# A change to a kernel

A Trainium2 kernel in raw Bass. Each change is traced through the code before it is run; then its result is given, and at the end why.

## The inputs

From the reference program:

~~~python
kernel_name = 'mk_vit_tower_d1_tok_img4096_r4_0de3b4'
~~~

The reference program's inputs, by name, type and shape:

~~~text
x: float32 [64, 128, 64, 2]
L0_tok_log_dt: float32 [128]
L0_tok_B: float32 [128, 64, 2]
L0_tok_inv_A_real: float32 [128, 64]
L0_tok_A_imag: float32 [128, 64]
L0_attn_wq: float32 [1024, 1024]
L0_attn_wk: float32 [256, 1024]
L0_attn_wv: float32 [256, 1024]
L0_attn_wo: float32 [1024, 1024]
L0_ffn_W_base: float32 [1024, 1024]
L0_ffn_b_base: float32 [1024]
L0_ffn_lora_A: float32 [16, 8, 1024]
L0_ffn_lora_B: float32 [16, 1024, 8]
L0_ffn_router_W: float32 [16, 1024]
L0_ffn_router_b: float32 [16]
L0_ffn_domain_prior: float32 [16]
L0_ffn_active: int32 [4]
~~~

## The kernel

This version passes the check below. Parts that the changes do not touch are left out, as marked.

~~~python
import math
from contextlib import ExitStack
import concourse.bass as bass
import numpy as np
from concourse import mybir
P = 128
ALU = mybir.AluOpType
ACT = mybir.ActivationFunctionType
AX_X = mybir.AxisListType.X
F32 = mybir.dt.float32
F16 = mybir.dt.float16
I32 = mybir.dt.int32
CB, T, NS, D = 64, 128, 64, 1024
L0 = 256
L1 = D // L0
CH = 8
NCH = T // CH
HQ, HKV, HD = 32, 8, 32
GR = HQ // HKV
KC = D // P
NQKV = (HQ + 2 * HKV) * HD
NQ, NO = NQKV // P, D // P
NE, NA, R = 16, 4, 8
AR = NA * R + NA
ROUND = 12582912.0
TURN = 6.2831850
# ... lines 27 to 31 left out
C_ID, C_Q, C_L0, C_MASK, C_COS, C_SIN, C_E = 0, 128, 129, 385, 513, 545, 577
# ... lines 33 to 35 left out
C_ALL = C_ONE + 1
def constants():
    c = np.zeros((P, C_ALL), np.float32)
    c[:, C_ID:C_ID + P] = np.eye(P)
    c[0::2, C_Q] = 0.25
    c[:, C_L0:C_L0 + L0] = np.arange(L0)[None, :]
    c[:, C_MASK:C_MASK + T] = np.where(np.arange(T)[None, :] <= np.arange(T)[:, None], 0.0, NEG)
    inv = (1.0 / np.float32(10000.0) ** (np.arange(0, HD, 2, dtype=np.float32) / HD)).astype(np.float32)
    ang = (np.arange(T, dtype=np.float32)[:, None] * inv[None, :]).astype(np.float32)
    cos, sin = np.cos(ang.astype(np.float64)), np.sin(ang.astype(np.float64))
    c[:, C_COS:C_COS + HD] = np.concatenate([cos, cos], 1).astype(np.float32) * LSHIFT
    c[:, C_SIN:C_SIN + HD] = np.concatenate([-sin, sin], 1).astype(np.float32) * LSHIFT
    c[0:NE, C_E] = np.arange(NE)
    c[:, C_DR:C_DR + R] = (np.arange(P)[:, None] % R) == np.arange(R)[None, :]
    c[:, C_OWN] = np.arange(P) // R
    c[:, C_ONE] = 1
    return c
def token_kernel(nc, sem, x, log_dt, b_re_im, inv_a, a_imag, const, ident, w, tok_h):
    with ExitStack() as ctx:
        def sb(name, shape, dt=F32):
            return ctx.enter_context(nc.sbuf_tensor(name, shape, dt))
        def pb(name, shape, dt=F32):
            return ctx.enter_context(nc.psum_tensor(name, shape, dt))
        ldt = sb("ldt", [P, 1])
        iar = sb("iar", [P, NS])
        aim = sb("aim", [P, NS])
        bri = sb("bri", [P, NS, 2])
        dt = sb("dt", [P, 1])
        ear = sb("ear", [P, NS])
        re = sb("re", [P, NS])
        turns = sb("turns", [P, 8, NS])
        whole = sb("whole", [P, 8, NS])
        sines = whole
        e0 = sb("e0", [P, NS])
        th = sb("th", [P, NS])
# ... lines 71 to 80 stand in the diff
        tab = sb("tab", [P, NT, P])
        tabc = sb("tabc", [P, 2, NT, CH])
# ... lines 83 to 93 stand in the diff
        ct2 = pb("ct2", [P, 2, CH, CB])
        kps = [pb(f"kps{i}", [P, 2, L0]) for i in range(4)]
        tps = [ct1, ct2]
        s_tabin = sem("tables_loaded")
        s_xin = [sem(f"x_loaded{i}") for i in range(2)]
        s_kst = w["k_stored"]
        s_at = sem("act_table_step")
        s_dt = sem("dve_table_step")
        s_whole = sem("table_whole_turns")
        s_tabh = sem("tables_ready")
        s_tt = sem("tables_turned")
        s_tev = sem("tables_copied")
# ... lines 106 to 120 stand in the diff
        s_kev = sem("k_copied")
        x_v = x.rearrange("c (j e) n r -> e c j (n r)", e=2)
        out_v = tok_h.rearrange("c h (q e l) -> e c h q l", e=2, l=L0)
        def chunks(eng, body):
            body(-1, 1)
            body(0, 0)
            body(1, 1)
            with eng.Fori(1, NCH // 2 - 2) as pair:
                body(pair * 2, 0)
                body(pair * 2 + 1, 1)
            for ch in range(NCH - 4, NCH):
                body(ch, ch % 2)
        def exists(ch):
            return not isinstance(ch, int) or 0 <= ch < NCH
        def by_step(c):
            return c.unsqueeze(2).to_broadcast([P, CH, L1, CB])
        def by_column(row, r):
            return tabc[:, r, row:row + L1].rearrange("p m h -> p h m").unsqueeze(3).to_broadcast([P, CH, L1, CB])
        block = ctx.enter_context(nc.Block())
        @block.sync
        def _(sp):
            sp.dma_start(const[:, :], ident).then_inc(s_tabin, 16)
            sp.dma_start(ldt[:, :], log_dt.rearrange("(h a) -> h a", a=1)).then_inc(s_tabin, 16)
            sp.dma_start(iar[:, :], inv_a).then_inc(s_tabin, 16)
            sp.dma_start(aim[:, :], a_imag).then_inc(s_tabin, 16)
            sp.dma_start(bri[:, :, :], b_re_im).then_inc(s_tabin, 16)
            def load_x(ch, r):
                for e in range(2):
                    sp.dma_start(xc[e * CB:(e + 1) * CB, r],
                                 x_v[e, :, bass.ds(ch * (CH // 2), CH // 2), :]).then_inc(s_xin[r], 16)
            load_x(0, 0)
            load_x(1, 1)
            at = 0
            for name in ("wq", "wk", "wv"):
# ... lines 155 to 172 stand in the diff
                pool.wait_ge(s_xin[r], (ch - r) * 16 + 32)
                if exists(ch - 2):
                    pool.wait_ge(s_ct, ch - 1)
                for a in range(2):
                    ins = nc.gpsimd.tensor_tensor(xs[:, r, :, :, a], xc[:, r, :, :, 1 - a],
                                                  const[:, C_ONE:C_ONE + 1].unsqueeze(1).to_broadcast([P, CH // 2, NS]), ALU.mult)
                ins.then_inc(s_swap, 1)
            def body(ch, r):
                if not exists(ch):
# ... lines 182 to 200 stand in the diff
                                           bass.bass_isa.ReduceOp.max).then_inc(w["s_all"], 1)
        @block.scalar
        def _(act):
            def step(ins):
                ins.then_inc(s_at, 1)
            act.wait_ge(s_tabin, 80)
            step(nc.scalar.activation(dt[:, :], ldt[:, :], ACT.Exp))
            step(nc.scalar.activation(ear[:, :], iar[:, :], ACT.Exp))
            act.wait_ge(s_dt, 1)
            step(nc.scalar.activation(e0[:, :], re[:, :], ACT.Exp))
# ... lines 211 to 228 stand in the diff
                    if exists(ch - 1):
                        act.wait_ge(s_kp, ch * CH)
                    for h in range(CH):
                        ins = nc.scalar.activation(v[:, nxt, h], const[:, C_L0:C_L0 + L0], ACT.Exp,
                                                   scale=tabc[:, nxt, NT - 2, h:h + 1])
# ... lines 234 to 260 stand in the diff
            def step(ins):
                n[0] += 1
                ins.then_inc(s_dt, 1)
                dve.wait_ge(s_dt, n[0])
            V = nc.vector
# ... lines 266 to 271 stand in the diff
            for m in range(1, L1):
                step(TS(turns[:, 2 * m], turns[:, 0], float(m * L0), None, ALU.mult))
                step(TS(turns[:, 2 * m + 1], turns[:, 0], float(m * L0), 0.25, ALU.mult, ALU.add))
            step(TS(tab_c[:, 0, NT - 1], turns[:, 0], 1.0, None, ALU.mult))
            TS(whole[:, :, :], turns[:, :, :], ROUND, -ROUND, ALU.add, ALU.add).then_inc(s_whole, 1)
            dve.wait_ge(s_whole, 1)
            step(TT(turns[:, :, :], turns[:, :, :], whole[:, :, :], ALU.subtract))
            dve.wait_ge(s_at, 8)
            t = [tmp[:, i] for i in range(18)]
            sin1, sinh = sines[:, 0], sines[:, 1]
            step(STT(t[0], sinh, -2.0, sinh, ALU.mult, ALU.mult))
            step(STT(t[1], e0[:, :], 1.0, th[:, :], ALU.add, ALU.mult))
            step(STT(t[2], t[0], 1.0, t[1], ALU.add, ALU.mult))
            step(TT(t[3], t[2], t[0], ALU.add))
            step(TT(t[4], e0[:, :], sin1, ALU.mult))
            step(TT(t[5], ear[:, :], ear[:, :], ALU.mult))
            step(TT(t[6], aim[:, :], aim[:, :], ALU.mult))
            step(TT(t[7], t[5], t[6], ALU.add))
            step(V.reciprocal(t[8], t[7]))
            step(TT(t[9], t[4], aim[:, :], ALU.mult))
            step(TT(t[10], t[3], ear[:, :], ALU.mult))
            step(TT(t[11], t[9], t[10], ALU.subtract))
            step(TT(t[12], t[3], aim[:, :], ALU.mult))
            step(TT(t[13], t[4], ear[:, :], ALU.mult))
            step(TT(t[14], t[12], t[13], ALU.add))
            step(TT(t[15], t[11], t[8], ALU.mult))
            step(TT(t[16], t[14], t[8], ALU.mult))
            br, bi = bri[:, :, 0], bri[:, :, 1]
            step(STT(t[0], t[15], 2.0, br, ALU.mult, ALU.mult))
            step(STT(t[1], t[16], 2.0, bi, ALU.mult, ALU.mult))
            step(TT(gre[:, 0], t[0], t[1], ALU.add))
            step(STT(t[2], t[15], 2.0, bi, ALU.mult, ALU.mult))
            step(STT(t[3], t[16], 2.0, br, ALU.mult, ALU.mult))
            step(TT(gim[:, 0], t[2], t[3], ALU.subtract))
            sc = sines[:, 2:2 * L1].rearrange("p (m a) n -> p a m n", a=2)
            step(TT(wim[:, :], wmag[:, :], sc[:, 0], ALU.mult))
            step(TT(wre[:, :], wmag[:, :], sc[:, 1], ALU.mult))
            g0r = gre[:, 0:1].to_broadcast([P, L1 - 1, NS])
            g0i = gim[:, 0:1].to_broadcast([P, L1 - 1, NS])
            step(TT(mix[:, 0], g0r, wre[:, :], ALU.mult))
            step(TT(mix[:, 1], g0i, wim[:, :], ALU.mult))
            step(TT(gre[:, 1:L1], mix[:, 0], mix[:, 1], ALU.subtract))
            step(TT(mix[:, 2], g0r, wim[:, :], ALU.mult))
            step(TT(mix[:, 3], g0i, wre[:, :], ALU.mult))
            step(TT(gim[:, 1:L1], mix[:, 2], mix[:, 3], ALU.add))
            step(V.tensor_copy(tab_c[:, 0, 0:L1], gre[:, :]))
            step(TS(tab_c[:, 1, 0:L1], gre[:, :], -1.0, None, ALU.mult))
            step(TS(tab_c[:, 0, L1:2 * L1], gim[:, :], -1.0, None, ALU.mult))
            step(TS(tab_c[:, 1, L1:2 * L1], gim[:, :], -1.0, None, ALU.mult))
            step(V.tensor_copy(tab_c[:, 0, NT - 2], re[:, :]))
            step(V.tensor_copy(tab_c[:, 1, NT - 2], re[:, :]))
            V.tensor_copy(tab_c[:, 1, NT - 1], tab_c[:, 0, NT - 1]).then_inc(s_tabh, 1)
            dve.wait_ge(s_tev, 2)
            def body(ch, r):
                nxt = 1 - r
# ... lines 327 to 343 stand in the diff
                    TT(v[:, r], v[:, r], u[:, r], ALU.mult).then_inc(s_v, 1)
# ... lines 345 to 352 stand in the diff
                    n_part = NQ * D // NCH
                    V.tensor_reduce(part_max[:, bass.ds(ch, 1)],
                                    w["raw_a"][:, :, :].rearrange("p i k -> p (i k)")[:, bass.ds(ch * n_part, n_part)],
                                    AX_X, ALU.max, apply_absolute_value=True).then_inc(s_part, 1)
            chunks(dve, body)
            dve.wait_ge(s_part, NCH)
            V.tensor_reduce(w["mx"][:, 0:1], part_max[:, :], AX_X, ALU.max).then_inc(w["s_mx"], 1)
        @block.tensor
        def _(pe):
            idt = const[:, C_ID:C_ID + P]
            pe.wait_ge(s_tabh, 1)
            for i in range(NT):
                half = NT // 2
                ps = tps[i // half][:, :, :, :].rearrange("p r a b -> p (r a b)")
                ins = nc.tensor.transpose(ps[:, i % half * P:(i % half + 1) * P], tab_h[:, i], idt)
                if i % half == half - 1:
                    ins.then_inc(s_tt, 1)
            pe.wait_ge(s_tev, 2)
# ... lines 371 to 399 stand in the diff
    with ExitStack() as ctx:
        def sb(name, shape, dt=F32):
            return ctx.enter_context(nc.sbuf_tensor(name, shape, dt))
        def pb(name, shape, dt=F32):
            return ctx.enter_context(nc.psum_tensor(name, shape, dt))
        const, id16, scal, minus_half = keep["const"], keep["id16"], keep["scal"], keep["minus_half"]
        raw_a, raw_b = w["raw_a"], w["raw_b"]
        spare = keep["b_lo"][:, :, :].rearrange("p c n -> p (c n)").bitcast(F32).rearrange("p (i n) -> p i n", i=4)
        la, rw, lbt = spare[:, 0], spare[0:NE, 1], spare[:, 2]
        lb = spare[:, 3].rearrange("p (c e r) -> p c e r", c=KC, e=NE)
        acti = sb("acti", [P, NA], I32)
        actf = sb("actf", [P, NA])
        hot = sb("hot", [NE, NA])
        own = sb("own", [P, NA])
        sel = sb("sel", [P, 4, NA, R])
        prb = sb("prb", [NE, 2])
        prw = sb("prw", [NE, 2, P])
        prs = sb("prs", [P, NA])
        mx, mxa = w["mx"], w["mxa"]
        ring = [pb(f"wt{i}", [P, 4, P]) for i in range(4)]
        ps_ar = pb("ps_ar", [P, KC, AR])
        ps_b = pb("ps_b", [P, 2, 512])
        ps_p = pb("ps_p", [P, 2, NA])
        s_in = [w["qkv_in"], w["wo_in"], sem("w_base_loaded"), sem("lora_b_loaded")]
        s_small = sem("small_weights_loaded")
        s_hot = sem("one_hots_step")
        s_sel = sem("selection_ready")
        s_all = w["s_all"]
        s_lmx = sem("later_maxima_by_partition")
        s_sc = sem("scale_step")
        s_pr = sem("priors_step")
        s_scal = [sem(f"scales_ready{i}") for i in range(4)]
        s_wt = sem("weights_turned")
        s_whi = sem("weights_high")
# ... lines 434 to 441 left out
        for i in range(NO):
            for a in range(2):
                jobs.append((raw_b, i, a, "o"))
# ... lines 445 to 451 left out
        def _(sp):
            for done in w["k_stored"]:
                sp.wait_ge(done, T // 8 * 32)
            sp.dma_start(la[:, :], w["lora_a"].rearrange("e r k -> (e r) k")).then_inc(s_small, 16)
            sp.dma_start(rw[:, :], w["router_w"]).then_inc(s_small, 16)
            sp.dma_start(acti[:, :], w["active"].rearrange("(o a) -> o a", o=1).to_broadcast([P, NA])).then_inc(s_small, 16)
            sp.dma_start(prb[:, 0:1], w["prior"].rearrange("(e o) -> e o", o=1)).then_inc(s_small, 16)
            sp.dma_start(prb[:, 1:2], w["router_b"].rearrange("(e o) -> e o", o=1)).then_inc(s_small, 16)
            sp.dma_start(keep["bias"][:, :], w["b_base"].rearrange("(o n) -> o n", o=1).to_broadcast([P, D])).then_inc(s_small, 16)
            for c in range(KC):
                sp.dma_start(lb[:, c], w["lora_b"][:, c * P:(c + 1) * P, :].rearrange("e o r -> o e r")).then_inc(s_in[3], 16)
            half = NO // 2
            for i in range(2):
                sp.wait_ge(s_wt, 2 * half * (i + 1))
                sp.dma_start(raw_a[:, i * half:(i + 1) * half],
                             w["wb"][i * half * P:(i + 1) * half * P].rearrange("(i p) k -> p i k", p=P)).then_inc(s_in[2], 16)
        @block.gpsimd
        def _(pool):
            nc.gpsimd.memset(minus_half[:, :], -0.5)
            nc.gpsimd.memset(keep["shift"][:, :], LSHIFT).then_inc(s_cst, 1)
            for i in (1, 2):
                pool.wait_ge(s_lmx, i)
                nc.gpsimd.partition_all_reduce(mxa[:, i:i + 1], mx[:, i:i + 1], P, bass.bass_isa.ReduceOp.max).then_inc(s_all, 1)
            pool.wait_ge(s_lmx, 4)
            nc.gpsimd.partition_all_reduce(mxa[:, 3:5], mx[:, 3:5], P, bass.bass_isa.ReduceOp.max).then_inc(s_all, 1)
        @block.scalar
        def _(act):
            nc.scalar.activation(id16[:, :], const[:, C_ID:C_ID + P], ACT.Copy).then_inc(s_cst, 1)
            def high(j):
# ... lines 481 to 484 left out
                nc.scalar.activation(keep[name + "_hi"][:, 4 * a:4 * a + 4, i * P:(i + 1) * P], ring[j % 4][:, :, :],
                                     ACT.Copy, scale=scal[:, S_QKV + TENSOR[name]:S_QKV + TENSOR[name] + 1]).then_inc(s_whi, 1)
# ... lines 487 to 489 left out
            nc.scalar.activation(lbt[:, :], ps_b[:, :, :].rearrange("p a b -> p (a b)"), ACT.Copy).then_inc(s_lbt, 1)
# ... lines 491 to 496 left out
            nc.scalar.activation(keep["lbs"][:, :], ps_b[:, :, :].rearrange("p a b -> p (a b)"), ACT.Copy,
                                 scale=scal[:, S_LB:S_LB + 1]).then_inc(s_lbt, 1)
            nc.scalar.activation(keep["ar_hi"][:, :, :], ps_ar[:, :, :], ACT.Copy,
                                 scale=scal[:, S_AR:S_AR + 1]).then_inc(s_lbt, 1)
# ... lines 501 to 503 left out
        def _(dve):
            V = nc.vector
            TS, TT, STT = V.tensor_scalar, V.tensor_tensor, V.scalar_tensor_tensor
# ... lines 507 to 519 left out
            def powers(c0, c1):
                m, p, s = mxa[:, c0:c1], scal[:, P_QKV + c0:P_QKV + c1], scal[:, c0:c1]
                scale_step(TS(m, m, 2.0 ** -20, None, ALU.max))
                scale_step(TS(p.bitcast(I32), m.bitcast(I32), 0x7F800000, None, ALU.bitwise_and))
                scale_step(TS(s.bitcast(I32), p.bitcast(I32), -1.0, float((127 + 14 + 127) << 23), ALU.mult, ALU.add))
            def col(i):
                return scal[:, i:i + 1]
            def low(j):
# ... lines 528 to 530 left out
                STT(keep[name + "_lo"][cut], ring[j % 4][:, :, :], col(S_QKV + TENSOR[name]), keep[name + "_hi"][cut],
                    ALU.mult, ALU.subtract).then_inc(s_wlo, 1)
            dve.wait_ge(s_all, 1)
            powers(0, 1)
            scale_step(TT(col(U_SC), col(P_QKV), col(P_QKV), ALU.mult))
            TS(col(U_SC), col(U_SC), -1.0 / math.sqrt(HD) / 64.0, None, ALU.mult).then_inc(s_scal[0], 1)
# ... lines 537 to 540 left out
            hot_step(TS(hot[:, :], actf[0:NE, :], const[0:NE, C_E:C_E + 1], None, ALU.is_equal))
            hot_step(TS(own[:, :], actf[:, :], const[:, C_OWN:C_OWN + 1], None, ALU.is_equal))
            for i in range(4):
                hot_step(TT(sel[:, i], own[:, :].unsqueeze(2).to_broadcast([P, NA, R]),
                            const[:, C_DR:C_DR + R].unsqueeze(1).to_broadcast([P, NA, R]), ALU.mult))
            for i in range(2):
                ins = TS(prw[:, i], const[0:NE, C_L0:C_L0 + P], 0.0, prb[:, i:i + 1], ALU.mult, ALU.add)
            ins.then_inc(s_sel, 1)
            dve.wait_ge(s_in[1], 16 * HQ)
            absmax(1, raw_b[:, :, :])
# ... lines 551 to 554 left out
            STT(col(U_O), col(P_QKV), 2.0 ** -17, col(P_O), ALU.mult, ALU.mult).then_inc(s_scal[1], 1)
            dve.wait_ge(s_ps, 1)
            TS(prs[:, :], ps_p[:, 0], 1e-12, None, ALU.add).then_inc(s_pr, 1)
# ... lines 558 to 570 left out
            TS(col(U_B), col(P_B), 2.0 ** -14 / XS, None, ALU.mult).then_inc(s_scal[2], 1)
            powers(3, 5)
            scale_step(TS(col(U_AR), col(P_AR), 2.0 ** -14 / XS, None, ALU.mult))
            STT(col(U_L), col(P_AR), SCALING * 2.0 ** -17, col(P_LB), ALU.mult, ALU.mult).then_inc(s_scal[3], 1)
            dve.wait_ge(s_pr, 2)
            TT(keep["lp"][:, :], prs[:, :], ps_p[:, 1], ALU.add)
            dve.wait_ge(s_lbt, 4)
            for i in (1, 3):
                rows = slice(32 * i, 32 * i + 32)
                STT(keep["lbs"][rows, :], ps_b[rows].rearrange("p a b -> p (a b)"), scal[rows, S_LB:S_LB + 1],
                    keep["lbs"][rows, :], ALU.mult, ALU.subtract)
            STT(keep["ar_lo"][:, :, :], ps_ar[:, :, :], col(S_AR), keep["ar_hi"][:, :, :], ALU.mult, ALU.subtract)
# ... lines 583 to 585 left out
        def _(pe):
            idt = const[:, C_ID:C_ID + P]
            def turn(j):
                raw, i, a, name = jobs[j]
                if i == 0 and a == 0:
                    pe.wait_ge(s_in[TENSOR[name]], {"qkv": 48, "o": 16 * HQ, "b": 32}[name])
# ... lines 592 to 621 left out
def tower(nc, sem, tok_h, keep, out):
    with ExitStack() as ctx:
        def sb(name, shape, dt=F32):
            return ctx.enter_context(nc.sbuf_tensor(name, shape, dt))
        def pb(name, shape, dt=F32):
            return ctx.enter_context(nc.psum_tensor(name, shape, dt))
        const, id16, scal, minus_half, shift = (keep[k] for k in ("const", "id16", "scal", "minus_half", "shift"))
# ... lines 629 to 636 left out
        rope_a = sb("rope_a", [P, 2, 16, HD])
        rope_b = sb("rope_b", [P, 2, 16, HD])
        heads = sb("heads", [P, 5, 8, P], F16)
        stack = sb("stack", [P, 5, 8, P], F16)
        v_next = sb("v_next", [P, HKV * HD])
        v_cur = sb("v_cur", [P, HKV * HD])
        marks = sb("marks", [P, 4])
        masked = sb("masked", [P, 2, GR, T])
        negmax = sb("negmax", [P, 2, GR])
        probs = sb("probs", [P, 2, GR, T])
        sums = sb("sums", [P, 2, GR])
        rsum = sb("rsum", [P, 2, GR])
        probs_t = sb("probs_t", [P, 4, GR * T])
        at_hi = sb("at_hi", [P, 2, GR, T], F16)
        at_lo = sb("at_lo", [P, 2, GR, T], F16)
# ... lines 652 to 669 left out
        score = [pb(f"score{i}", [P, GR, T]) for i in range(2)]
        turned = pb("turned", [P, GR, T])
        pv = pb("pv", [P, GR, T])
# ... lines 673 to 711 left out
        s_z = sem("z_scaled")
# ... lines 713 to 717 left out
        s_v = sem("v_taken")
# ... lines 719 to 726 left out
        def turns(eng, turn):
            for b in range(-2, 3):
                turn(b, b >= 0, b >= -1, True, b >= 1, b >= 2)
            with eng.Fori(3, CB - 2) as b:
                turn(b, True, True, True, True, True)
            for b in range(CB - 2, CB + 2):
                turn(b, b < CB, b < CB - 1, False, b <= CB, True)
        def some(n):
            return not isinstance(n, int) or n > 0
# ... lines 736 to 740 left out
        def _(sp):
            def turn(b, attention, qkv, norm, rest, finish):
                if norm:
                    await_(sp, s_xn, b + 2)
                    sp.dma_start(hin[:, :], tok_h[bass.ds(b + 2, 1)].rearrange("o t k -> (o t) k")).then_inc(s_hin, 16)
                if finish:
                    sp.wait_ge(s_lev, (b - 1) * 2)
                    sp.dma_start(out[bass.ds(b - 2, 1)].rearrange("o t k -> (o t) k"), r[:, :]).then_inc(s_out, 16)
                if attention:
                    await_(sp, s_wev, b * 2)
                    sp.dma_start(hres[:, :], tok_h[bass.ds(b, 1)].rearrange("o t k -> (o t) k")).then_inc(s_hres, 16)
            turns(sp, turn)
            sp.wait_ge(s_out, CB * 16)
        @block.gpsimd
        def _(pool):
            def turn(b, attention, qkv, norm, rest, finish):
                def normalise(u):
# ... lines 758 to 760 left out
                    nc.gpsimd.tensor_tensor(p, p, rsum[:, u % 2].unsqueeze(2).to_broadcast([P, GR, T]),
                                            ALU.mult).then_inc(s_norm, 1)
                def rope(j):
                    n, a, hs = b + 1, j % 2, 8 if j == 0 else 16
                    pool.wait_ge(s_rope, n * 3 + (j + 1))
                    nc.gpsimd.tensor_tensor(rope_a[:, a, 0:hs], rope_a[:, a, 0:hs], rope_b[:, a, 0:hs],
                                            ALU.add).then_inc(s_rope2, 1)
# ... lines 768 to 772 left out
                if attention:
                    pool.wait_ge(s_vev, b + 1)
                    await_(pool, s_pv, b * 2)
                    nc.gpsimd.tensor_tensor(v_cur[:, :], v_next[:, :], shift[:, :].to_broadcast([P, HKV * HD]),
                                            ALU.mult).then_inc(s_v, 1)
# ... lines 778 to 796 left out
                if rest:
                    pool.wait_ge(s_yn, b)
                    nc.gpsimd.tensor_tensor(r[:, :], r[:, :], keep["bias"][:, :], ALU.add).then_inc(s_bias, 1)
# ... lines 800 to 803 left out
        def _(act):
            A = nc.scalar.activation
            def turn(b, attention, qkv, norm, rest, finish):
                n, m, p = b + 1, b + 2, b - 1
                def exps(u):
# ... lines 809 to 812 left out
                    for g in range(GR):
                        ins = A(probs[:, u % 2, g], masked[:, u % 2, g], ACT.Exp, bias=negmax[:, u % 2, g:g + 1],
                                scale=-1.0, accum_out=sums[:, u % 2, g:g + 1])
                    ins.then_inc(s_exp, 1)
                def copy_turned(c, u):
# ... lines 818 to 820 left out
                    A(probs_t[:, u % 4], turned[:, :, :].rearrange("p g t -> p (g t)"), ACT.Copy).then_inc(s_tev, 1)
                def attention_high(c, a):
                    act.wait_ge(s_pv, c * 2 + (a + 1))
                    await_(act, s_w, c * 2)
                    A(at_hi[:, a], pv[:, :, :], ACT.Copy).then_inc(s_ahi, 1)
                def heads_high(c):
# ... lines 827 to 830 left out
                    if c == "k":
                        src = rope_a[:, 0, 0:8].unsqueeze(2).to_broadcast([P, 8, 2, HD])
                        dst = heads[:, 4].rearrange("p h (s w d) -> p h s w d", s=2, w=2)[:, :, :, 0]
                    else:
                        src = rope_a[:, job % 2, c % 2 * 8:c % 2 * 8 + 8].unsqueeze(2).to_broadcast([P, 8, 2, HD])
                        dst = heads[:, c, :, 0:2 * HD].rearrange("p h (s d) -> p h s d", s=2)
                    A(dst, src, ACT.Copy).then_inc(s_hhi, 1)
                def copy_stack(of, c):
                    at = 4 if c == "k" else c
                    act.wait_ge(s_st, of * 5 + TURNED[c])
                    if some(of):
                        act.wait_ge(s_score, of * 8 - (8 - min(2 * at + 2, 8)))
                    A(stack[:, at], bank_a[0 if c == 2 else 1][:, :].bitcast(F16).rearrange("p (h t) -> p h t", t=T),
                      ACT.Copy).then_inc(s_sev, 1)
                def high(dst, bank, i, ready, count, free, used, done):
                    act.wait_ge(ready, count + (i + 1))
                    await_(act, free, used)
                    A(dst[:, 4 * i:4 * i + 4], bank[:, :].rearrange("p (c t) -> p c t", c=4), ACT.Copy).then_inc(done, 1)
# ... lines 849 to 864 left out
                if qkv:
                    act.wait_ge(s_kv, n + 1)
                    await_(act, s_v, n)
                    A(v_next[:, :], bank_a[0][:, HKV * HD:2 * HKV * HD], ACT.Copy).then_inc(s_vev, 1)
# ... lines 869 to 891 left out
                if rest:
                    act.wait_ge(s_lmax, b)
                    A(lexp[:, :], logit[:, :], ACT.Exp, bias=lmax[:, 0:1], scale=1.0, accum_out=lsum[:, 0:1]).then_inc(s_lexp, 1)
# ... lines 895 to 910 left out
                if rest:
                    act.wait_ge(s_zt, b)
                    await_(act, s_lo, p * 2)
                    A(zt[:, :], pv[:, 0, 0:P // 2].bitcast(F16), ACT.Copy).then_inc(s_zev, 1)
            turns(act, turn)
        @block.vector
        def _(dve):
            V = nc.vector
            TS, TT, STT = V.tensor_scalar, V.tensor_tensor, V.scalar_tensor_tensor
            def col(i):
                return scal[:, i:i + 1]
            def turn(b, attention, qkv, norm, rest, finish):
                n, m, p, f = b + 1, b + 2, b - 1, b - 2
                def maxima(u):
# ... lines 925 to 928 left out
                    for g in range(GR):
                        ins = V.tensor_tensor_reduce(masked[:, u % 2, g], score[u % 2][:, g], const[:, C_MASK:C_MASK + T],
                                                     col(U_SC), 3e38, ALU.add, ALU.min, negmax[:, u % 2, g:g + 1])
# ... lines 932 to 937 left out
                def attention_low(c, a):
                    dve.wait_ge(s_ahi, c * 2 + (a + 1))
                    await_(dve, s_w, c * 2)
                    TT(at_lo[:, a], pv[:, :, :], at_hi[:, a], ALU.subtract).then_inc(s_alo, 1)
                def rope(j):
                    if j == 0:
                        dve.wait_ge(s_vev, n + 1)
                        src, hs = bank_a[0][:, 0:HKV * HD], 8
# ... lines 946 to 953 left out
                    src = src.rearrange("p (h d) -> p h d", d=HD)
                    half = HD // 2
                    cos = const[:, C_COS:C_COS + HD].unsqueeze(1).to_broadcast([P, hs, HD])
                    TT(rope_a[:, a, 0:hs], src, cos, ALU.mult)
                    for lo, hi in ((0, half), (half, 0)):
                        sin = const[:, C_SIN + lo:C_SIN + lo + half].unsqueeze(1).to_broadcast([P, hs, half])
                        ins = TT(rope_b[:, a, 0:hs, lo:lo + half], src[:, :, hi:hi + half], sin, ALU.mult)
                    ins.then_inc(s_rope, 1)
                def heads_low(c):
                    dve.wait_ge(s_hhi, n * 5 + MADE[c])
                    if c == "k":
                        at, full = 4, rope_a[:, 0, 0:8]
                        dst = heads[:, 4].rearrange("p h (s w d) -> p h s w d", s=2, w=2)[:, :, :, 1]
                    else:
                        at, full = c, rope_a[:, (c // 2 + 1) % 2, c % 2 * 8:c % 2 * 8 + 8]
                        dst = heads[:, c, :, 2 * HD:4 * HD].rearrange("p h (s d) -> p h s d", s=2)
                    hi = heads[:, at, :, 0:HD].unsqueeze(2).to_broadcast([P, 8, 2, HD])
                    TT(dst, full.unsqueeze(2).to_broadcast([P, 8, 2, HD]), hi, ALU.subtract).then_inc(s_heads, 1)
                def norm_stats(src, stats, mv, var, mark, s_bn, c, last):
# ... lines 973 to 980 left out
                    TS(var[:, :], mv[:, 1:2], EPS, 1.0 / (XS * XS), ALU.add, ALU.mult).then_inc(s_bn, 1)
                def low(dst, hi, bank, i, s_hi, count, done):
                    dve.wait_ge(s_hi, count + (i + 1))
                    TT(dst[:, 4 * i:4 * i + 4], bank[:, :].rearrange("p (c t) -> p c t", c=4), hi[:, 4 * i:4 * i + 4],
                       ALU.subtract).then_inc(done, 1)
                def add_wo(i):
# ... lines 987 to 991 left out
                    STT(r[:, cut], bank_b[1 - i][:, :], col(U_O), hres[:, cut], ALU.mult, ALU.add).then_inc(s_wev, 1)
                    dve.wait_ge(s_wev, p * 2 + (i + 1))
                def add_out(i, bank, scale, ready, before, count, done):
# ... lines 995 to 997 left out
                    STT(r[:, cut], bank[:, :], col(scale), r[:, cut], ALU.mult, ALU.add).then_inc(done, 1)
# ... lines 999 to 1013 left out
                if norm:
                    dve.wait_ge(s_rstd1, m + 1)
                    await_(dve, s_xt, m * 2)
                    TS(xn[:, :], hin[:, :], mv1[:, 0:1], rstd1[:, 0:1], ALU.subtract, ALU.mult).then_inc(s_xn, 1)
# ... lines 1018 to 1041 left out
                if rest:
                    dve.wait_ge(s_rstd2, b)
                    await_(dve, s_yt, p * 2)
                    TS(yn[:, :], r[:, :], mv2[:, 0:1], rstd2[:, 0:1], ALU.subtract, ALU.mult).then_inc(s_yn, 1)
# ... lines 1046 to 1063 left out
                if rest:
                    dve.wait_ge(s_ar, b)
                    STT(logit[:, :], bank_b[0][:, NA * R:AR], col(U_AR), keep["lp"][:, :], ALU.mult, ALU.add).then_inc(s_zd, 1)
# ... lines 1067 to 1070 left out
                if rest:
# ... lines 1072 to 1074 left out
                    TS(alpha[:, :], lexp[:, :], lrec[:, 0:1], LSHIFT, ALU.mult, ALU.mult).then_inc(s_zd, 1)
                    dve.wait_ge(s_zd, p * 4 + 3)
                    TT(za[:, :].rearrange("p (a r) -> p a r", r=R), bank_b[0][:, 0:NA * R].rearrange("p (a r) -> p a r", r=R),
                       alpha[:, :].unsqueeze(2).to_broadcast([P, NA, R]), ALU.mult).then_inc(s_z, 1)
                    dve.wait_ge(s_z, b)
# ... lines 1080 to 1083 left out
                    TT(zs[:, 1], zb, zs[:, 0], ALU.subtract).then_inc(s_zs, 1)
# ... lines 1085 to 1097 left out
        def _(pe):
            MM = nc.tensor.matmul
            idt = const[:, C_ID:C_ID + P]
            def turn(b, attention, qkv, norm, rest, finish):
                n, m, p, f = b + 1, b + 2, b - 1, b - 2
                def scores(u):
# ... lines 1104 to 1107 left out
                    for g in range(GR):
                        h = u * GR + g
                        ins = MM(score[u % 2][:, g], stack[:, h // 8, h % 8], stack[:, 4, u], start=True, stop=True)
                    ins.then_inc(s_score, 1)
                def turn_probs(c, u):
# ... lines 1113 to 1115 left out
                    for g in range(GR):
                        ins = nc.tensor.transpose(turned[:, g], probs[:, u % 2, g], idt)
                    ins.then_inc(s_turn, 1)
                def attend(c, a):
                    pe.wait_ge(s_tev, c * 8 + (4 * a + 4))
                    pe.wait_ge(s_v, c + 1)
# ... lines 1122 to 1126 left out
                    for k in range(4):
                        ins = MM(pv[32 * k:32 * k + 32].rearrange("p g t -> p (g t)"),
                                 v_cur[:, (4 * a + k) * HD:(4 * a + k + 1) * HD], probs_t[:, k],
# ... lines 1130 to 1142 left out
                at = tuple((lambda t: lambda c: t[:, c // 4, c % 4])(t) for t in (at_hi, at_lo))
# ... lines 1144 to 1157 left out
                def wo(j, part):
# ... lines 1159 to 1184 left out
                if finish:
                    pe.wait_ge(s_z, f + 1)
# ... lines 1187 to 1285 left out
def vit_tower_kernel(nc, x, log_dt, b_re_im, inv_a, a_imag, wq, wk, wv, wo, wb, b_base, lora_a, lora_b,
                     router_w, router_b, prior, active, const_in, out):
    tok_h = nc.dram_tensor("tok_h", [CB, T, D], F32).ap()
    with ExitStack() as ctx:
        def sem(name):
            return ctx.enter_context(nc.semaphore(name))
        def sb(name, shape, dt=F32):
            return ctx.enter_context(nc.sbuf_tensor(name, shape, dt))
        const = sb("const", [P, C_ALL])
        raw_scope = ctx.enter_context(ExitStack())
        raw_a = raw_scope.enter_context(nc.sbuf_tensor("raw_a", [P, NQ, D], F32, side="right"))
        raw_b = raw_scope.enter_context(nc.sbuf_tensor("raw_b", [P, NO, D], F32, side="right"))
        weights = {"wq": wq, "wk": wk, "wv": wv, "wo": wo, "wb": wb, "b_base": b_base, "lora_a": lora_a,
                   "lora_b": lora_b, "router_w": router_w, "router_b": router_b, "prior": prior, "active": active,
                   "raw_a": raw_a, "raw_b": raw_b, "qkv_in": sem("qkv_loaded"), "wo_in": sem("wo_loaded"),
# ... lines 1301 to 1303 left out
        token_kernel(nc, sem, x, log_dt, b_re_im, inv_a, a_imag, const, const_in, weights, tok_h)
        keep = {"const": const, "id16": sb("id16", [P, P], F16), "scal": sb("scal", [P, N_SCALES]),
                "minus_half": sb("minus_half", [P, 1]), "shift": sb("shift", [P, 1]),
                "bias": sb("bias", [P, D]), "lp": sb("lp", [P, NA]),
                "lbs": sb("lbs", [P, D], F16)}
# ... lines 1309 to 1334 left out
~~~

## The check

Each version is built for the chip and then run in the instruction-level simulator with its race detector on. The run must end, and the outputs must be finite and agree with the reference within bounds. A version can fail by a data race, a semaphore race, a deadlock, NaN or inf, wrong values, a read of memory that it has not written, or a refusal by the build. The simulator fills memory that was never written with NaN and refuses most reads of bytes that still belong to an earlier tile. The race detector takes semaphore waits and drains, with what follows from them, as order. Queue order serves between TensorE's matmuls and transposes, except in the row-tile case below; on another engine it does not order a compute instruction's write after an earlier compute instruction's read, whatever the distance. It also counts as data races, when nothing orders them, two engines on one PSUM bank and 32-partition quadrant, reads included; two matmuls from different row tiles of one tiling mode into one bank and quadrant; and two Pool instructions in which different Q7 cores both read or both write the same 16 partitions, the cores being counted from each operand's start partition. A wait on an engine's compute instruction covers its earlier compute instructions. Most reads of SBUF or PSUM bytes last written under another tensor's name are refused, padding included.

## Change 1, to the kernel above

~~~diff
--- before.py
+++ after.py
@@ -71,10 +71,8 @@
         wmag = sb("wmag", [P, L1 - 1, NS])
         wre = sb("wre", [P, L1 - 1, NS])
         wim = sb("wim", [P, L1 - 1, NS])
-        tmp = sb("tmp", [P, 18, NS])
         gre = sb("gre", [P, L1, NS])
         gim = sb("gim", [P, L1, NS])
-        mix = sb("mix", [P, 6, L1 - 1, NS])
         NT = 2 * L1 + 2
         tab_h = sb("tab_h", [P, NT, P])
         tab_c = tab_h[:, :, :].rearrange("p t (n a) -> p a t n", a=2)
@@ -83,11 +81,14 @@
         xc = sb("xc", [P, 2, CH // 2, NS, 2])
         xs = sb("xs", [P, 2, CH // 2, NS, 2])
         u = sb("u", [P, 2, CH, L0])
-        k = sb("k", [P, CH, L0])
+        k = sb("k", [P, CH, L0], I32)
+        qb = sb("qb", [P, 1])
         v = sb("v", [P, 2, CH, L0])
         z = sb("z", [P, 2, CH, L1, CB])
-        c2 = sb("c2", [P, CH, CB])
-        z2 = sb("z2", [P, CH, L1, CB])
+        z2 = sb("z2", [P, 2, CH, L1, CB])
+        spare = z2[:, :].rearrange("p a h l c -> p a (h l c)")
+        tmp = spare[:, 0, 0:18 * NS].rearrange("p (i n) -> p i n", n=NS)
+        mix = spare[:, 1, 0:18 * NS].rearrange("p (i m n) -> p i m n", i=6, n=NS)
         part_max = sb("part_max", [P, NCH])
         kout = ctx.enter_context(nc.sbuf_tensor("kout", [P, 2, 4, 2, L0], F32, side="right"))
         ct1 = pb("ct1", [P, 2, CH, CB])
@@ -106,15 +107,12 @@
         s_tabc = sem("chunk_tables")
         s_swap = sem("x_swapped")
         s_ct = sem("c_turned")
-        s_u = sem("turns_ready")
         s_k = sem("whole_turns")
         s_f = sem("fraction_ready")
         s_e = sem("decay_ready")
         s_sin = sem("sine_ready")
         s_v = sem("v_ready")
-        s_c2 = sem("second_c_copied")
-        s_z1 = sem("z_first")
-        s_z2 = sem("z_second")
+        s_z12 = sem("z_parts")
         s_z = sem("z_ready")
         s_kp = sem("k_in_psum")
         s_part = sem("maxima_of_parts")
@@ -155,18 +153,28 @@
                 n = w[name].shape[0] // P
                 sp.dma_start(w["raw_a"][:, at:at + n], w[name].rearrange("(i p) k -> p i k", p=P)).then_inc(w["qkv_in"], 16)
                 at += n
+            def load_wo(h):
+                to = h // 16 * 512 + h % GR * P + h // GR % 4 * HD
+                sp.dma_start(w["raw_b"][:, :, to:to + HD],
+                             w["wo"].rearrange("(i p) k -> p i k", p=P)[:, :, h * HD:(h + 1) * HD]).then_inc(w["wo_in"], 16)
+            def store(c):
+                for g in range(CH // 4):
+                    sp.wait_ge(s_kev, c * CH + g * 4 + 4)
+                    for e in range(2):
+                        sp.dma_start(out_v[e, :, bass.ds(c * CH + g * 4, 4)],
+                                     kout[e * CB:(e + 1) * CB, g % 2]).then_inc(s_kst[g % 2], 16)
             def body(ch, r):
-                if not exists(ch):
-                    return
-                if exists(ch + 2):
-                    sp.wait_ge(s_ct, ch + 1)
-                    load_x(ch + 2, r)
-                for g in range(CH // 4):
-                    sp.wait_ge(s_kev, ch * CH + g * 4 + 4)
-                    for e in range(2):
-                        sp.dma_start(out_v[e, :, bass.ds(ch * CH + g * 4, 4)],
-                                     kout[e * CB:(e + 1) * CB, g % 2]).then_inc(s_kst[g % 2], 16)
-            chunks(sp, body)
+                if exists(ch + 3):
+                    sp.wait_ge(s_ct, ch + 2)
+                    load_x(ch + 3, 1 - r)
+                if exists(ch):
+                    load_wo(2 * ch)
+                    load_wo(2 * ch + 1)
+                if exists(ch - 1):
+                    store(ch - 1)
+            for ch in range(-1, NCH):
+                body(ch, ch % 2)
+            store(NCH - 1)
         @block.gpsimd
         def _(pool):
             def swap(ch, r):
@@ -182,19 +190,12 @@
                     pool.wait_ge(s_tabin, 80)
                     swap(0, 0)
                     swap(1, 1)
-                if not exists(ch + 1):
-                    return
-                nxt = 1 - r
-                pool.wait_ge(s_c2, ch + 2)
-                pool.wait_ge(s_tabc, ch + 2)
-                if exists(ch):
-                    pool.wait_ge(s_z, ch + 1)
-                nc.gpsimd.tensor_tensor(z2[:, :], by_step(c2[:, :, :]), by_column(L1, nxt), ALU.mult).then_inc(s_z2, 1)
-                pool.wait_ge(s_z2, ch + 2)
-                pool.wait_ge(s_z1, ch + 2)
-                nc.gpsimd.tensor_tensor(z[:, nxt], z[:, nxt], z2[:, :], ALU.add).then_inc(s_z, 1)
-                if exists(ch) and exists(ch + 2):
-                    swap(ch + 2, r)
+                else:
+                    pool.wait_ge(s_z12, ch + 1)
+                    pool.wait_ge(s_v, ch + 1)
+                    nc.gpsimd.tensor_tensor(z[:, r], z[:, r], z2[:, r], ALU.add).then_inc(s_z, 1)
+                if exists(ch + 3):
+                    swap(ch + 3, 1 - r)
             chunks(pool, body)
             pool.wait_ge(w["s_mx"], 1)
             nc.gpsimd.partition_all_reduce(w["mxa"][:, 0:1], w["mx"][:, 0:1], P,
@@ -211,18 +212,20 @@
             step(nc.scalar.activation(th[:, :], re[:, :], ACT.Tanh, scale=0.5))
             for m in range(1, L1):
                 step(nc.scalar.activation(wmag[:, m - 1], re[:, :], ACT.Exp, scale=float(m * L0)))
-            act.wait_ge(s_dt, 11)
+            act.wait_ge(s_dt, 12)
             step(nc.scalar.activation(sines[:, :, :], turns[:, :, :], ACT.Sin, scale=TURN))
-            for h in range(HQ):
-                at = h // 16 * 512 + h % GR * P + h // GR % 4 * HD
-                act.dma_start(w["raw_b"][:, :, at:at + HD],
-                             w["wo"].rearrange("(i p) k -> p i k", p=P)[:, :, h * HD:(h + 1) * HD]).then_inc(w["wo_in"], 16)
             act.wait_ge(s_tt, 2)
             half = NT // 2
             for i in range(2):
                 nc.scalar.activation(tab[:, i * half:(i + 1) * half, :],
                                      tps[i][:, :, :, :].rearrange("p r a b -> p (r a b)")[:, 0:half * P]
                                      .rearrange("p (a b) -> p a b", b=P), ACT.Copy).then_inc(s_tev, 1)
+            def copies(c, h0, h1):
+                for h in range(h0, h1):
+                    act.wait_ge(s_kp, c * CH + h + 1)
+                    if h % 4 == 0 and (not isinstance(c, int) or c >= 1):
+                        act.wait_ge(s_kst[h // 4 % 2], c * 32)
+                    nc.scalar.activation(kout[:, h // 4 % 2, h % 4], kps[h % 4][:, :, :], ACT.Copy).then_inc(s_kev, 1)
             def body(ch, r):
                 def decay(nxt):
                     act.wait_ge(s_tabc, ch + 2)
@@ -234,27 +237,17 @@
                     ins.then_inc(s_e, 1)
                 def sine(nxt):
                     act.wait_ge(s_f, ch + 2)
-                    nc.scalar.activation(u[:, nxt], u[:, nxt], ACT.Sin, scale=TURN).then_inc(s_sin, 1)
-                def copies(h0, h1):
-                    for h in range(h0, h1):
-                        act.wait_ge(s_kp, ch * CH + h + 1)
-                        if h % 4 == 0 and (not isinstance(ch, int) or ch >= 1):
-                            act.wait_ge(s_kst[h // 4 % 2], ch * 32)
-                        nc.scalar.activation(kout[:, h // 4 % 2, h % 4], kps[h % 4][:, :, :], ACT.Copy).then_inc(s_kev, 1)
-                parts = (decay, sine) if r else (sine, decay)
+                    nc.scalar.activation(u[:, nxt], u[:, nxt], ACT.Sin, bias=qb[:, 0:1], scale=TURN).then_inc(s_sin, 1)
+                if exists(ch - 1):
+                    copies(ch - 1, 0, CH if r else 4)
                 if exists(ch + 1):
-                    act.wait_ge(s_ct, ch + 2)
-                    if exists(ch):
-                        act.wait_ge(s_z2, ch + 1)
-                    nc.scalar.activation(c2[:, :, :], ct2[:, 1 - r], ACT.Copy).then_inc(s_c2, 1)
-                    parts[0](1 - r)
-                if exists(ch):
-                    copies(0, 3)
+                    (decay if r else sine)(1 - r)
+                if exists(ch - 1) and not r:
+                    copies(ch - 1, 4, CH)
                 if exists(ch + 1):
-                    parts[1](1 - r)
-                if exists(ch):
-                    copies(3, CH)
+                    (sine if r else decay)(1 - r)
             chunks(act, body)
+            copies(NCH - 1, 0, CH)
         @block.vector
         def _(dve):
             n = [0]
@@ -266,6 +259,7 @@
             TS, TT, STT = V.tensor_scalar, V.tensor_tensor, V.scalar_tensor_tensor
             dve.wait_ge(s_tabin, 80)
             dve.wait_ge(s_at, 2)
+            step(TS(qb[:, :], const[:, C_Q:C_Q + 1], TURN, None, ALU.mult))
             step(TS(re[:, :], ear[:, :], dt[:, 0:1], -1.0, ALU.mult, ALU.mult))
             step(TS(turns[:, 0], aim[:, :], dt[:, 0:1], 1.0 / (2 * math.pi), ALU.mult, ALU.mult))
             step(TS(turns[:, 1], turns[:, 0], 0.5, None, ALU.mult))
@@ -327,17 +321,17 @@
                 if exists(ch + 1):
                     if exists(ch - 1):
                         dve.wait_ge(s_e, ch)
-                        dve.wait_ge(s_z2, ch)
                     V.tensor_copy(tabc[:, nxt], tab[:, :, bass.ds((ch + 1) * CH, CH)]).then_inc(s_tabc, 1)
                     dve.wait_ge(s_tabc, ch + 2)
                     for h in range(CH):
-                        ins = TS(u[:, nxt, h], const[:, C_L0:C_L0 + L0], tabc[:, nxt, NT - 1, h:h + 1],
+                        ins = TS(k[:, h], const[:, C_L0:C_L0 + L0], tabc[:, nxt, NT - 1, h:h + 1],
                                  const[:, C_Q:C_Q + 1], ALU.mult, ALU.add)
-                    ins.then_inc(s_u, 1)
-                    dve.wait_ge(s_u, ch + 2)
-                    TS(k[:, :], u[:, nxt], ROUND, -ROUND, ALU.add, ALU.add).then_inc(s_k, 1)
+                    ins.then_inc(s_k, 1)
                     dve.wait_ge(s_k, ch + 2)
-                    TT(u[:, nxt], u[:, nxt], k[:, :], ALU.subtract).then_inc(s_f, 1)
+                    for h in range(CH):
+                        ins = STT(u[:, nxt, h], const[:, C_L0:C_L0 + L0], tabc[:, nxt, NT - 1, h:h + 1], k[:, h],
+                                  ALU.mult, ALU.subtract)
+                    ins.then_inc(s_f, 1)
                 if exists(ch):
                     dve.wait_ge(s_e, ch + 1)
                     dve.wait_ge(s_sin, ch + 1)
@@ -345,8 +339,10 @@
                 if exists(ch + 1):
                     dve.wait_ge(s_ct, ch + 2)
                     if exists(ch - 1):
+                        dve.wait_ge(s_z, ch)
                         dve.wait_ge(s_kp, ch * CH)
-                    TT(z[:, nxt], by_step(ct1[:, nxt]), by_column(0, nxt), ALU.mult).then_inc(s_z1, 1)
+                    TT(z[:, nxt], by_step(ct1[:, nxt]), by_column(0, nxt), ALU.mult)
+                    TT(z2[:, nxt], by_step(ct2[:, nxt]), by_column(L1, nxt), ALU.mult).then_inc(s_z12, 1)
                 if exists(ch):
                     if not isinstance(ch, int) or ch < 2:
                         dve.wait_ge(w["qkv_in"], 48)
@@ -371,29 +367,28 @@
             def turn_c(ch, r):
                 pe.wait_ge(s_swap, ch + 1)
                 if exists(ch - 2):
-                    pe.wait_ge(s_z1, ch - 1)
-                    pe.wait_ge(s_c2, ch - 1)
+                    pe.wait_ge(s_z12, ch - 1)
                 for j in range(CH // 2):
                     for src, dst in ((xc, ct1), (xs, ct2)):
                         ins = nc.tensor.transpose(dst[:, r, 2 * j:2 * j + 2].rearrange("p a b -> p (a b)"),
                                                   src[:, r, j], idt)
                 ins.then_inc(s_ct, 1)
             def body(ch, r):
-                if exists(ch):
-                    pe.wait_ge(s_z, ch + 1)
-                    pe.wait_ge(s_v, ch + 1)
-                    for h in range(CH):
-                        if h >= 4 or exists(ch - 1):
-                            pe.wait_ge(s_kev, ch * CH + (h - 3))
-                        for q in range(2):
-                            ins = nc.tensor.matmul(kps[h % 4][:, q], z[:, r, h, 2 * q:2 * q + 2].rearrange("p a b -> p (a b)"),
-                                                   v[:, r, h], start=True, stop=True)
-                        ins.then_inc(s_kp, 1)
-                    if exists(ch + 2):
-                        turn_c(ch + 2, r)
-                else:
+                if not exists(ch):
                     turn_c(0, 0)
                     turn_c(1, 1)
+                    return
+                if exists(ch + 2):
+                    turn_c(ch + 2, r)
+                pe.wait_ge(s_z, ch + 1)
+                pe.wait_ge(s_v, ch + 1)
+                for h in range(CH):
+                    if h >= 4 or exists(ch - 1):
+                        pe.wait_ge(s_kev, ch * CH + (h - 3))
+                    for q in range(2):
+                        ins = nc.tensor.matmul(kps[h % 4][:, q], z[:, r, h, 2 * q:2 * q + 2].rearrange("p a b -> p (a b)"),
+                                               v[:, r, h], start=True, stop=True)
+                    ins.then_inc(s_kp, 1)
             chunks(pe, body)
 S_QKV, S_O, S_B, S_AR, S_LB, U_SC, U_O, U_B, U_AR, U_L, P_QKV, P_O, P_B, P_AR, P_LB, N_SCALES = range(16)
 def prepare_weights(nc, sem, w, keep):
~~~

### Trace

1. Hunks in order.
 - Buffers: `tmp` and `mix` become views of `z2`, which doubles to [P,2,CH,L1,CB]; `k` becomes I32; `qb` is new; `c2` goes.
 - Semaphores: `s_u`, `s_c2`, `s_z1`, `s_z2` go; `s_z12` arrives.
 - Sync: `load_wo` moves here, x loads move to chunk ch+3, and `store(ch - 1)` trails by one chunk.
 - Pool: only the z add remains; swap moves to ch+3.
 - Scalar: `wait_ge(s_dt, 11)` becomes 12, the wo loads leave, `copies` lag by one chunk, and Sin gains `bias=qb`.
 - Vector: a new first step writes `qb`; k is made by a converting TS, the fraction by STT, and both z products run here.
 - Tensor: `turn_c(ch + 2)` precedes the matmuls, and its wait becomes `s_z12`.

2. Space. `z2` grows by 8192 bytes per partition. `tmp` returns 18·64·4 = 4608, `mix` 6·3·64·4 = 4608, `c2` 8·64·4 = 2048. The left side shrinks by about 3 KiB, even with `qb`. No space fault.

3. Views. Each half of `spare` has 8·4·64 = 2048 elements, and 18·64 = 1152 fit. `mix` splits into 6·3·64. Their bytes carry the name `z2` throughout, so no read crosses a tensor name. The first z2 write in slot 0 comes after the `tmp` users, and each of those was a `step` that waits for itself. This closes.

4. x loads. At ch=-1, r=1: wait `s_ct` >= 1, then `load_x(2, 0)`. Slot 0 held chunk 0, whose turn is complete at 1, and that turn waited on the swap. At ch=12, `load_x(15, 1)` waits `s_ct` >= 14, which covers chunk 13 in slot 1. Pool wants (ch-r)·16+32, that is 32 for chunk 0 and 64 for chunk 2, and each load gives 32. Swap ch+3 writes `xs[1-r]` behind that load, hence behind the turn of ch+1. Counts agree.

5. wo loads. ch 0..15 gives heads 0..31, each adding 16, so `16 * HQ` is still reached.

6. Z path. For chunk 0, DVE at ch=-1 waits `s_ct` >= 1, writes z[0] and z2[0], and `s_z12` becomes 1. Pool at ch=0 waits `s_z12` >= 1 and `s_v` >= 1, adds, and gives `s_z` 1. For reuse, DVE at ch=1 writes slot 0 for chunk 2 after `s_z` >= 1 and `s_kp` >= 8, so both the Pool read and the matmul reads are over. `turn_c(2)` overwrites ct1/ct2 slot 0 after `s_z12` >= 1. Each ct slot is 8·64·4 = 2048 bytes, one bank, so PE on one slot and DVE on the other do not meet in a bank. Each product has only one PSUM input, as the Trainium skill's PSUM page requires of VectorE.

7. Could the lagging copies deadlock? PE for chunk 0 fills kps 0..3, then waits `s_kev` >= 1. ACT at body 0 has no copies; it does sine then decay for chunk 1, both fed by DVE at body 0. ACT at body 1 then runs copies(0, 0, 8). DVE at body 1 waits `s_kp` >= 8, which those copies release. Copies of c=1 wait `s_kst` >= 32, fed by `store(0)` at SP body 1, whose own x wait is `s_ct` >= 3. PE supplies that by `turn_c(2)` at the start of body 0. No cycle. The last `copies(NCH - 1, 0, CH)` meets `store(NCH - 1)`.

8. k as I32. The second pass gives iota·turn − k without the quarter, which `qb` = 0.25·TURN adds inside Sin. The result is the old phase if the conversion rounds to nearest; the Trainium skill does not state that rounding. This stays open and is not counted as a fault.

9. The new first step, `step(TS(qb[:, :], const[:, C_Q:C_Q + 1], TURN, None, ALU.mult))`, shifts every later `s_dt` value by one. Old count: `re` 1, turns[0] 2, turns[1] 3, six from the m loop to 9, `tab_c` 10, subtract 11. New count: `qb` 1, `re` 2, turns[0] 3, turns[1] 4, m loop 10, `tab_c` 11, subtract 12. The Sin wait was moved to 12, which is right. Which other wait uses `s_dt`? The scalar block has `act.wait_ge(s_dt, 1)` before `step(nc.scalar.activation(e0[:, :], re[:, :], ACT.Exp))`.

10. Was that wait moved too? The scalar hunk starts at the line of `th` (old line 211). The wait and the `e0` line stand just above it, outside every hunk, so the wait is still 1.

11. Follow it. DVE waits `s_at` >= 2 and runs `qb`; `s_dt` becomes 1. DVE then passes its own wait of 1 and issues the write of `re`. ACT passes `wait_ge(s_dt, 1)` on that same increment and issues Exp reading `re`. Nothing orders the write before the read: the value 1 covers only `qb`. `th` and the three `wmag` exponentials read `re` too, with no wait until 12. In the old code 1 meant `re` was written.

12. How does it show? ACT's read of `re` and DVE's write of `re` are unordered on every schedule, a data race on SBUF. If ACT reads first, the bytes are still the NaN fill, so a NaN or unwritten read is a possible face of the same fault. The race detector judges by order, so the race itself does not depend on timing.

13. The space, slot, bank and deadlock checks close, and the rounding is unstated. The stale `wait_ge(s_dt, 1)` is certain and sits in the table set-up, before any chunk. The forecast is a data race on `re` between ScalarE and VectorE, ranked above a NaN or an unwritten read.

Verdict before the run: it fails with a data race (chance of passing: 3 in 100).

### Result

The version failed with a data race.

~~~text
RaceCondition: Single-core race (core 0)
READ(re) without proper synchronization with prior op WRITE(re) which is DVE instruction #2, but this READ is only synchronized with DVE instructions through #1.
Prior Instruction I-635 : DVE TensorScalarPtr wait:S[dve_table_step]>=1 out=[dt.float32@re_set:[[64, 128], [1, 64]]] in=[dt.float32@ear_set:[[64, 128], [1, 64]], dt.float32@dt_set:[[1, 128], [1, 1]], -1] op0=AluOpType.mult reverse0=False op1=AluOpType.mult reverse1=False apply_transpose=False is_tensor_scalar_addr=False is_scalar_tensor_tensor=False is_tensor_tensor_scan=False negate_second_output=False  update:S[dve_table_step]++1
Current Instruction I-324 : ACT Activation wait:S[dve_table_step]>=1 out=[dt.float32@e0_set:[[64, 128], [1, 64]]] in=[dt.float32@re_set:[[64, 128], [1, 64]], 0, 1, 0] func=ActivationFunctionType.Exp  update:S[act_table_step]++1
~~~

## Trying a fix

Steps 9 to 11 found this fault. The message's DVE instruction #2 is the write of `re`, now behind `qb`; I-324, the Exp into `e0`, waits `dve_table_step` >= 1 and so covers DVE only through #1. The wait must become 2.

~~~diff
--- before.py
+++ after.py
@@ -208,5 +208,5 @@
             step(nc.scalar.activation(dt[:, :], ldt[:, :], ACT.Exp))
             step(nc.scalar.activation(ear[:, :], iar[:, :], ACT.Exp))
-            act.wait_ge(s_dt, 1)
+            act.wait_ge(s_dt, 2)
             step(nc.scalar.activation(e0[:, :], re[:, :], ACT.Exp))
             step(nc.scalar.activation(th[:, :], re[:, :], ACT.Tanh, scale=0.5))
~~~

A count of 2 covers the writes of `qb` and `re`, so `e0`, `th` and the three `wmag` exponentials all follow `re`. DVE reaches 2 without needing ACT beyond `s_at` >= 2, so no deadlock arises. The other printed ACT wait is already 12. What remains is a fault the early stop hid: the unproven rounding of `k` into I32, or a left-out line. The slot counts close on a recount, so a pass is likely. Chance of passing: 89 in 100.

The patched version passed the check.

The run confirms that the race on `re` was the fault that stopped the version and that it hid no second failure; the patched version was not run on a chip. The patch cures the fault and keeps every part of the change. It makes the Exp into `e0` wait for `qb` only because DVE runs that step before `re`. Leaving the wait at 1 and moving the `qb` step behind the step that writes `re`, but before `dve.wait_ge(s_at, 8)`, would also order the read. Behind that wait it would deadlock, because the ACT Sin that brings `s_at` to 8 waits for `s_dt` >= 12.

## Why change 1 failed

The deciding rule is that a count covers only the increments up to it, so the value must be recounted when an increment is put in front. It rests on the code's order of steps and on the message. Before the change `re` was the first step, and the wait for 1 protected its readers. The Trainium skill's architecture overview says that engines run independently and that unsynchronized access to one memory is a real hazard. A chip could thus compute `e0` from stale `re` (not run).

The trace in hindsight. The forecast was right. Steps 9 to 11 decided it. The patched version keeps the lagging copies, the `z2` views and the I32 `k`, and it passed. That bears out steps 3 and 7 and settles the doubt of step 8 for the simulator; the rounding on a chip is not run.

To carry over. When a change adds, removes or moves an increment anywhere in a counted semaphore sequence, recheck every wait on that semaphore in every engine's block, including waits that the diff does not show, and ask which instruction each value now stands for.
